# A change to a kernel

A Trainium2 kernel in Tile. Each change is traced through the code before it is run; then its result is given, and at the end why.

## The inputs

From the reference program:

~~~python
kernel_name = 'mk_gnn_resnorm_d1_gnn_r16_466f2a'
~~~

The reference program's inputs, by name, type and shape:

~~~text
x: float32 [3125, 128]
src: int32 [100000]
dst: int32 [100000]
edge_type_5: int32 [100000]
L0_gnn_W_Q: float32 [5, 8, 128, 16]
L0_gnn_W_K: float32 [5, 8, 128, 16]
L0_gnn_W_V: float32 [5, 8, 128, 16]
L0_gnn_attn_bias: float32 [5, 8]
L0_gnn_out_proj_w: float32 [128, 128]
L0_gnn_out_proj_b: float32 [128]
L0_gnn_ln_gamma: float32 [128]
L0_gnn_ln_beta: float32 [128]
~~~

## The kernel

This version passes the check below. Parts that the changes do not touch are left out, as marked.

~~~python
import math
from contextlib import ExitStack
import concourse.bass as bass
import concourse.tile as tile
from concourse import mybir
from concourse._compat import with_exitstack
from concourse.masks import make_identity
# ... lines 8 to 13 stand in the diff
PSUM = bass.MemoryType.PSUM
DRAM = bass.MemoryType.DRAM
P = 128
N = 3125
NT = 25
NP = NT * P
R = 5
HEADS = 8
HD = 16
H = 128
# ... lines 24 to 29 left out
SW = H + 2 * HEADS
J = 34
# ... lines 32 to 36 left out
GE = 512
T = GE // P
NGR = -(-E // GE)
HG = 99
HR = NGR - HG
G3 = 3
STEPS = [NGR % G3] + [G3] * (NGR // G3)
NST = len(STEPS)
G0 = [sum(STEPS[:k]) for k in range(NST + 1)]
AT = [(k, i) for k in range(NST) for i in range(STEPS[k])]
WN = 25
WR = WN * R
# ... lines 49 to 54 stand in the diff
SEG = 64
WIDE = GE + 2 * SEG
MW = WIDE + 2
MP = -(-MW // 64) * 64
OPEN = 2.0 ** -100
PADS = GE - SEG - (E - (NGR - 1) * GE) + (2 * HG - NGR) * (GE - SEG)
PW = H + HEADS
# ... lines 62 to 72 left out
B0 = [0] + [T * g + 1 for g in G0[1:-1]] + [NT0]
# ... lines 74 to 92 left out
):
# ... lines 94 to 101 left out
    n_bad = nc.values_load(n_bad_i[0:1, 0:1], min_val=0, max_val=1 << 22)
# ... lines 103 to 107 left out
def slack(b):
    n = min(P * b, N)
    e = E * n / N
    return int(5.0 * max(e * (1 - e / E), 0.0) ** 0.5) + 16 if 0 < n < N else 0
def full_at(b):
    last = P * E // N * (b + 1) + slack(b + 1)
    return -(-min(E, last) // GE) - 1 if b < NT - 1 else NGR - 1
def tiles_of(g):
    return -(-min(GE, E - g * GE) // P)
def block_of(g):
    return min(
        b for b in range(NT)
        if b == NT - 1 or P * E // N * (b + 1) - slack(b + 1) >= min(E, (g + 1) * GE)
# ... lines 121 to 123 left out
):
    nc = tc.nc
    def behind(gather, other):
        if other is not None:
            tc.add_manual_dep(
# ... lines 129 to 131 left out
                reason="leave",
# ... lines 133 to 135 left out
    dram = ctx.enter_context(tc.tile_pool(name="dram", bufs=1, space=DRAM))
    kv_d = dram.tile([((NT - 1) * P + 64) * R, KVW], F32, name="kv_d")
    q_d = dram.tile([NP * R * 3, H], BF16, name="q_d")
    key_d = dram.tile([NGR, GE], BF16, name="key_d")
# ... lines 140 to 147 left out
    first15 = keep("first15", [1, NGR * T], I32)
    oT = keep("oT", [P, N + WN])
# ... lines 150 to 164 left out
    load = pre.enter_context(tc.tile_pool(name="load", bufs=1))
    pps = pre.enter_context(tc.tile_pool(name="pps", bufs=1, space=PSUM))
    work = pre.enter_context(tc.tile_pool(name="work", bufs=2))
    zero = load.tile([P, GE], BF16, name="zero")
    nc.vector.memset(zero, 0.0)
    none = pps.tile([P, GE], F32, name="none", tag="pr", bufs=4)
    def busy(n):
        for _ in range(n):
# ... lines 173 to 180 left out
    at, step = T * G0[EARLY0 + 1] * P, T * G3 * P
# ... lines 182 to 187 left out
    def load_x(c0, c1, queue=nc.sync):
# ... lines 189 to 209 left out
    def load_rows(name, a, pad):
        t = load.tile([HG, 2, GE], I32, name=name)
        nc.vector.memset(t[:, 1, :], pad)
        nc.sync.dma_start(t[:, 0, :], a[: HG * GE].rearrange("(g i) -> g i", i=GE))
        nc.sync.dma_start(
            t[: HR - 1, 1, :], a[HG * GE : (NGR - 1) * GE].rearrange("(g i) -> g i", i=GE)
        )
        return t
    def last_row(t, a):
        rest = E - (NGR - 1) * GE
        nc.sync.dma_start(
            t[HR - 1 : HR, 1, :rest], a[(NGR - 1) * GE :].rearrange("(g i) -> g i", g=1)
        )
    mid = SEG + 1
    dst_w = load.tile([HG, 2, mid + GE + SEG], I32, name="dst_w")
    nc.vector.memset(dst_w[:, 1, :], FAR)
    nc.vector.memset(dst_w[:, 0, :mid], -1)
    def rows_of(first, n):
        return bass.AP(
            tensor=dst.tensor, offset=dst.offset + first * GE - mid, ap=[[GE, n], [1, mid + GE + SEG]]
# ... lines 230 to 232 left out
    dst_r = dst_w[:, :, mid : mid + GE]
# ... lines 234 to 238 left out
    nc.sync.dma_start(
        dst_w[0:1, 0, mid:], dst[: GE + SEG].rearrange("(g i) -> g i", g=1)
    )
    rest = E - (NGR - 1) * GE
    nc.sync.dma_start(
        dst_w[HR - 1 : HR, 1, : mid + rest],
        dst[(NGR - 1) * GE - mid :].rearrange("(g i) -> g i", g=1),
# ... lines 246 to 274 left out
    def lowest(i):
        if i == 0:
            nc.vector.memset(lo, 0.0)
        for b in range(i, NT - 1, 4):
            a, e = (full_at(b + j) + 1 if b + j < NT - 1 else NGR for j in range(2))
            if a < e:
                nc.vector.memset(lo[:, a:e], float(P * (b + 1)))
    def highest(i):
        for b in range(i, NT, 4):
            mine = [g for g in range(NGR) if block_of(g) == b]
            if mine:
                nc.vector.memset(hi[:, mine[0] : mine[-1] + 1], float(P * (b + 1) - 1))
    def clear(i):
        n = -(-(N + WN) // 4)
        nc.vector.memset(oT[:, i * n : min((i + 1) * n, N + WN)], 0.0)
# ... lines 290 to 295 left out
    def early_types():
        nc.vector.tensor_scalar(
            nkx, early_turned_up("early_typ", early_typ), -float(P), row_of,
# ... lines 299 to 304 left out
    def early_gather(n, leave=None):
        for _ in range(n):
# ... lines 307 to 309 left out
            behind(
# ... lines 311 to 316 left out
                leave,
            )
    early_gather(LEAD)
    def turn(b):
        tp = pps.tile([P, P], F32, name="tp", tag="tr", bufs=2)
        nc.tensor.transpose(tp, xn[:, b, :], ident)
        xT = work.tile([P, P], F32, name="xT", bufs=6)
        (nc.vector.tensor_copy if b == 0 else nc.scalar.copy)(xT, tp)
        return xT
    kv_to = wkv.rearrange("h r s (k d) -> h s r k d", d=HD)
    q_to = wq.rearrange("h r (k d) -> h r k d", d=HD)
    for n, d0 in enumerate(range(0, HD, 4)):
        if n == 2:
            xT = {b: turn(b) for b in range(2)}
        wp = pps.tile([P, 4, 2, R, HEADS], F32, name="wp", tag="pr", bufs=4)
        for d in range(4):
            nc.tensor.transpose(
                wp[:, d].rearrange("h s r k -> h (s r k)"), wn[:, d0 + d :: HD],
                ident[: 2 * R * HEADS, : 2 * R * HEADS],
            )
        for s in range(2):
            (nc.scalar.copy if n % 2 else nc.vector.tensor_copy)(
                kv_to[:, s, :, :, d0 : d0 + 4], wp[:, :, s].rearrange("h d r k -> h r k d")
            )
    held = {}
# ... lines 342 to 345 left out
    def query_weights(d0):
        wnq = held["wnq"]
        wp = pps.tile([P, 8, R, HEADS], F32, name="wpq", tag="wp", bufs=2)
        for d in range(8):
            nc.tensor.transpose(
                wp[:, d].rearrange("h r k -> h (r k)"), wnq[:, d0 + d :: HD],
                ident[: R * HEADS, : R * HEADS],
            )
        nc.scalar.copy(q_to[:, :, :, d0 : d0 + 8], wp.rearrange("h d r k -> h r k d"))
# ... lines 355 to 358 left out
    def begins():
        ends = load.tile([HG, 2, T + 1], F32, name="ends")
        nc.vector.tensor_copy(ends[:, :, :T], dst_r[:, :, ::P])
        nc.vector.tensor_copy(ends[:, :, T], dst_r[:, :, GE - 1])
        for s in range(2):
            n = HR if s else HG
            rows = pps.tile([P, HG, T], F32, name="rows", tag="wp", bufs=2)[0:1, :n]
            tails = pps.tile([P, HG], F32, name="tails", tag="tr", bufs=2)[0:1, :n]
            for t in range(T):
                nc.tensor.matmul(
                    rows[:, :, t], ends[:, s, t : t + 1], ident[:HG, :n], start=True, stop=True
                )
            nc.tensor.matmul(tails, ends[:, s, T:], ident[:HG, :n], start=True, stop=True)
# ... lines 372 to 378 stand in the diff
            marks.append(nc.vector.tensor_copy(lrf[:, 0, g], tails))
            if s:
                at = NTILE - 1 - HG * T
                nc.vector.tensor_copy(lrf[:, 0, NGR - 1 :], lr)
                nc.vector.tensor_tensor(
                    last, lrf[:, 0, NGR - 1 :],
                    rows.rearrange("o g t -> o (g t)")[:, at : at + 1], op=ALU.subtract,
                )
        nc.vector.memset(first15[:, NTILE:], 0)
# ... lines 388 to 395 left out
    def spills():
        nc.vector.scalar_tensor_tensor(
            gap[:, 1:], gap[:, 1:], float(R), nkey[:, T - 1, : NGR - 1],
# ... lines 399 to 427 left out
    def lanes():
# ... lines 429 to 435 left out
        nc.vector.scalar_tensor_tensor(
            rsum, five, -float(R), rsum, op0=ALU.is_gt, op1=ALU.mult
# ... lines 438 to 442 left out
    def table(b, xT):
# ... lines 444 to 447 left out
        for n, (c0, c1) in enumerate(((0, 4), (4, 8), (8, 10))):
            pr = pps.tile([P, 4, H], F32, name="pr", tag="pr", bufs=4)
            nc.tensor.matmul(
                pr[:, : c1 - c0, :], xT, wf[:, c0:c1, :], start=True, stop=True
# ... lines 452 to 457 left out
            done = (c0, c1) if b == NT - 1 else (0, c1)
            if b == NT - 1 or c1 == 2 * R:
                nc.sync.dma_start(
                    rows[:, done[0] * H : done[1] * H],
                    kvs[:n_, done[0] : done[1]].rearrange("p s h -> p (s h)"),
                )
    kvrow = load.tile([HG, 2, GE], F32, name="kvrow")
    keyr = load.tile([HG, 2, GE], F32, name="keyr")
    near = load.tile([HG, 2, T], F32, name="near")
    typr = load.tile([HG, 2, GE], F32, name="typr")
    def keys_a():
# ... lines 469 to 471 left out
        for s in range(2):
            nc.vector.tensor_scalar(
                keyr[:, s, :], dst_r[:, s, :], basef[:, s : s + 1], float(R),
                op0=ALU.subtract, op1=ALU.mult,
            )
        nc.vector.tensor_copy(near, keyr[:, :, ::P])
# ... lines 478 to 481 left out
    def keys_b():
        nc.vector.tensor_tensor(keyr, keyr, typ_r, op=ALU.add)
        keyb = load.tile([HG, 2, GE], BF16, name="keyb")
        nc.vector.tensor_tensor(
            keyb.rearrange("g s (t i) -> g (s t) i", i=P),
            keyr.rearrange("g s (t i) -> g (s t) i", i=P),
            near.rearrange("g s t -> g (s t)")[:, :, None].to_broadcast([HG, 2 * T, P]),
# ... lines 489 to 491 left out
    def keys_c():
        nc.vector.scalar_tensor_tensor(
            kvrow.rearrange("g s i -> g (s i)"), src_r.rearrange("g s i -> g (s i)"), float(R),
# ... lines 495 to 522 left out
    def put_typ(ep, s, r):
        n = HR if s else HG
        mark = nc.vector.tensor_scalar(
            shut[:, r, s * HG * T : (s * HG + n) * T],
            ep[:, :n].rearrange("p g t -> p (g t)"), float(r), SHUT,
# ... lines 528 to 531 left out
    srt = load.tile([HG, 2, GE], BF16, name="srt")
    def sorted_rows():
        nc.vector.tensor_tensor(
            srt[:, :, : GE - 1], dst_r[:, :, : GE - 1], dst_r[:, :, 1:], op=ALU.is_gt
        )
    def count_rows():
        nc.vector.tensor_reduce(vio[:HG, 0:1], srt[:, :, : GE - 1], AX.XY, ALU.add)
    def short_rows():
        nc.vector.tensor_tensor(
            srt[:, :, : GE - SEG], dst_r[:, :, : GE - SEG], dst_r[:, :, SEG:], op=ALU.is_equal
        )
    def count_short():
        nc.vector.tensor_reduce(vio[:HG, 1:2], srt[:, :, : GE - SEG], AX.XY, ALU.add)
    def wide_ends():
        nc.vector.tensor_tensor(lrf[:, 1, :], lrf[:, 0, :], frf, op=ALU.subtract)
        nc.vector.tensor_scalar(
            lrf[:, 1, :], lrf[:, 1, :], float(WN - 1), None, op0=ALU.is_gt, op1=ALU.add,
# ... lines 549 to 562 left out
    def short_tiles():
# ... lines 564 to 567 left out
        nc.vector.tensor_scalar(
            spans, spans, float(QN - 1), None, op0=ALU.is_gt, op1=ALU.add,
            accum_out=vio[:HG, 6:7],
        )
    def short_end():
        nc.vector.tensor_scalar(
            vio[0:1, 7:8], last, float(QN - 1), None, op0=ALU.is_gt
        )
    def checks():
# ... lines 577 to 579 left out
        nc.vector.tensor_scalar_add(n_bad_i, vio[0:1, 0:1], -float(PADS + 1))
# ... lines 581 to 588 left out
    def late_x():
        load_x(20, NT - 1)
        nc.sync.dma_start(xn[: N - full, NT - 1, :], x[full:])
    side = {
# ... lines 593 to 613 left out
        22: [lambda: spot(0)],
    }
    def store_rows(b, q3):
        nc.sync.dma_start(
            q_d[b * P * R * 3 : (b + 1) * P * R * 3, :].rearrange("(p c) h -> p (c h)", c=3 * R),
            q3.rearrange("p r s h -> p (r s h)"),
        )
    first_q = 4
    live = {}
    def groups(k):
        return range(G0[k], G0[k + 1]) if 0 <= k < NST else ()
    def starts(table, a, b, engine):
        _, at = nc.values_load_multi_w_load_instructions(
# ... lines 627 to 633 stand in the diff
    SPE, ACTE = mybir.EngineType.SP, mybir.EngineType.Activation
    def fetch_keys(k):
        n = B0[k + 1] - B0[k]
        live["kt", k] = kt = ahead.tile([3 * QR, TB * P], BF16, name="kt", bufs=1)
        keys = key_d.rearrange("g e -> (g e)")[B0[k] * P : B0[k + 1] * P]
        nc.sync.dma_start(kt[:, : n * P], keys.partition_broadcast(3 * QR))
    def spot(k):
        n = (B0[k + 1] - B0[k]) * P
        hot = ahead.tile([3 * QR, TB * P], BF16, name="hot", bufs=1)
        kt = live.pop(("kt", k))
        for a in range(0, n, T * P):
            b = min(a + T * P, n)
            if n - b == P:
                b = n
            made = nc.vector.tensor_scalar(
                hot[:, a:b], kt[:, a:b], row_in[: 3 * QR], None, op0=ALU.is_equal
            )
            if b == n:
                break
        live["hot", k] = hot
# ... lines 654 to 663 stand in the diff
        nc.tensor.transpose(tp, xn[:, b, :], ident)
        made["xt", b] = xt = work.tile([P, P], F32, name="xT", bufs=6)
        nc.scalar.copy(xt, tp)
        made["q3", b] = work.tile([P, R, 3, H], BF16, name="q3", tag="kvs", bufs=4)
    def product_q(b, c0, c1):
        n_ = c1 - c0
        pr = pps.tile([P, 4, H], F32, name="pr", tag="pr", bufs=4)
        nc.tensor.matmul(pr[:, :n_], made["xt", b], wq[:, c0:c1, :], start=True, stop=True)
        made["pr", b, c0] = pr[:, :n_]
        nc.scalar.copy(made["q3", b][:, c0:c1, 0, :], pr[:, :n_])
    def parts_q(b, c0, c1):
        pr, q3 = made["pr", b, c0], made["q3", b][:, c0:c1]
# ... lines 676 to 680 left out
    for b in range(NT):
        if b + 2 < NT:
            xT[b + 2] = turn(b + 2)
        table(b, xT.pop(b))
        for f in side.get(b, ()):
# ... lines 686 to 692 left out
    for n, (b, c0, c1) in enumerate(halves):
# ... lines 694 to 696 left out
        for h in halves[max(n - 1, 0) : n] + (halves[-1:] if n == len(halves) - 1 else []):
            parts_q(*h)
            if h[1]:
                store_rows(h[0], made["q3", h[0]])
# ... lines 701 to 713 left out
    ps = ctx.enter_context(tc.tile_pool(name="ps", bufs=1, space=PSUM))
    late = kv_tile("kv_late", KVB - KVA)
    mid = ps.tile([P, 4 * P], F32, name="mid")
    qe = ps.tile([P, T * G3, H], F32, name="qe")
    fin = ps.tile([P, 4 * P], F32, name="fin")
    flow = ctx.enter_context(tc.tile_pool(name="flow", bufs=2))
    def place(k):
        at = k % KVB
        return (early, at * T * G3) if at < KVA else (late, (at - KVA) * T * G3)
    def runs(a, b):
        out_ = []
        for q in range(a, b):
# ... lines 726 to 728 left out
            if out_ and out_[-1][0] is kv and out_[-1][2] == at:
# ... lines 730 to 734 left out
    assert max(early_at) < NST - 1
    tiles = [
# ... lines 737 to 740 left out
        for k in range(NST)
    ]
    issued = []
    def gather(leave=None, n=1):
        for q in sum(tiles, [])[len(issued) :][: max(n, 0)]:
            ((kv, at, _),) = runs(q, q + 1)
            behind(
# ... lines 748 to 753 left out
                leave,
            )
            issued.append(q)
    def point(k, j, leave):
        at = k + (j + 1) / POINTS
        at += KV_LEAD - (KV_LEAD - KV_LOW) * min(max(at / (NST - 3), 0.0), 1.0)
        whole = min(int(at), NST)
        n = sum(len(t) for t in tiles[:whole])
        if whole < NST:
            n += int((at - whole) * len(tiles[whole]) + 1e-6)
        gather(leave, n - len(issued))
    def turn_q(b):
        tp = mid[:, 3 * P :]
# ... lines 767 to 773 stand in the diff
            live["q3", b] = flow.tile([P, R, 3, H], BF16, name="q3", bufs=2)
        pr = fin[:, : (c1 - c0) * H].rearrange("p (c h) -> p c h", h=H)
        nc.tensor.matmul(pr, live["xT", b], wq[:, c0:c1, :], start=True, stop=True)
        live["pr", b, c0] = pr, live["q3", b][:, c0:c1], c1 - c0
    def first_part(b, c0):
        pr, q3, n = live["pr", b, c0]
        nc.scalar.copy(q3[:, :, 0, :], pr)
    def remainder(b, c0):
        pr, q3, n = live.pop(("pr", b, c0))
        nc.vector.tensor_tensor(pr, pr, q3[:, :, 0, :], op=ALU.subtract)
        live["rem", b, c0] = pr, q3
    def second_part(b, c0):
        rem, q3 = live["rem", b, c0]
        nc.scalar.copy(q3[:, :, 1, :], rem)
# ... lines 788 to 790 left out
    def store_q(b):
        live.pop(("xT", b))
        store_rows(b, live.pop(("q3", b)))
    def fetch_masks(k):
        live["mk", k] = mk = flow.tile([L3, MW], BF16, name="mk", bufs=2)
        for i, g in enumerate(groups(k)):
# ... lines 797 to 799 left out
    def spread_q(k):
        hot, qw = live.pop(("hot", k)), live.pop(("qw", k))
        n = B0[k + 1] - B0[k]
        dest = [qe[:, j, :] for j in range(min(n, T * G3))]
        if k == 0:
            live["qe0"] = qe0 = fin[:, :H]
            dest = [qe0] + dest
        for j in range(n):
            spread = nc.tensor.matmul(
                dest[j], hot[:, j * P : (j + 1) * P], qw[:, j, :], start=True, stop=True
            )
        return spread
    def heads(a):
        return a.rearrange("p g (k d) -> p g k d", d=HD)
    def products(k, c0=0, c1=None):
        a, b = B0[k] + c0, B0[k + 1] if c1 is None else B0[k] + c1
# ... lines 816 to 822 left out
        for kv, c0, c1 in runs(a, b):
            m = n + c1 - c0
            made = nc.vector.tensor_tensor(
# ... lines 826 to 828 left out
        return made
    def piece(k, g):
        n = len(groups(k))
        c0, c1 = T * g, min(T * (g + 1), B0[k + 1] - B0[k])
        a, b = B0[k] + c0, B0[k] + c1
        made = products(k, c0, c1)
        lg = qe[:, c0, : (b - a) * HEADS].rearrange("p (t k) -> p t k", k=HEADS)
        m = 0
        for kv, d0, d1 in runs(a, b):
            summed = nc.vector.tensor_reduce(
                lg[:, m : m + d1 - d0], heads(kv[:, d0:d1, :H]), AX.X, ALU.add
            )
            m += d1 - d0
        into = lanes_of(k).rearrange("p (u j) r k -> p j u r k", u=T)
        closed(into[:, g + 1 : g + 2, : b - a], lg, a)
        if b - a < T:
            nc.vector.memset(lanes_of(k)[:SEG, (T - 1) * (G3 + 1) + n], 0.0)
        return made, summed
    def lanes_of(k):
        if ("lx", k) not in live:
            live["lx", k] = flow.tile([P, T * (G3 + 1), R, HEADS], F32, name="lx", bufs=2)
        return live["lx", k]
# ... lines 851 to 857 stand in the diff
            ),
            shut[:, :, q0 : q0 + n].rearrange("p r n -> p n r")[:, :, :, None].to_broadcast(
                [P, n, R, HEADS]
            ).rearrange("p (g u) r k -> p g u r k", g=m),
            op=ALU.add,
        )
    def logits(k):
        n = len(groups(k))
        lx = lanes_of(k)
        into = lx.rearrange("p (u j) r k -> p j u r k", u=T)
        a, m = max(B0[k], 1), B0[k + 1] - max(B0[k], 1)
        if k == 0:
            l0 = spare[:, T * G3 :]
            ((kv, c0, c1),) = runs(0, 1)
            nc.vector.tensor_reduce(l0, heads(kv[:, c0:c1, :H]), AX.X, ALU.add)
            closed(into[:, 0:1, T - 1 :], l0, 0)
            nc.vector.memset(lx[P - SEG :, (T - 2) * (G3 + 1)], 0.0)
        lg = spare[:, :m]
        n = 0
        for kv, c0, c1 in runs(a, B0[k + 1]):
            made = nc.vector.tensor_reduce(
                lg[:, n : n + c1 - c0], heads(kv[:, c0:c1, :H]), AX.X, ALU.add
            )
            n += c1 - c0
        live["lg", k] = lg
        return made
    def closed_lanes(k):
        n, lg, lx = len(groups(k)), live.pop(("lg", k)), live["lx", k]
# ... lines 886 to 896 stand in the diff
            lanes_of(k + 1)
            new, old = (
                live["lx", j].rearrange("p (u j) r k -> p u j (r k)", u=T)[:, T - 2 :]
                for j in (k + 1, k)
            )
            nc.scalar.copy(new[:, :, 0], old[:, :, n])
        del live["lx", k]
    def turned_lanes(k, c, p, w, t, j):
        n = len(groups(k))
        j += (t + T - 1) % T * (G3 + 1)
        nc.tensor.transpose(
            live["lt", k][: n * LANES, c : c + w],
# ... lines 909 to 911 left out
    def backward_masks(k):
        n = len(groups(k)) * LANES
        at = live["lt", k][:n, SEG + WIDE :]
        nc.scalar.copy(at, live["mk", k][:n, 2:].bitcast(F32))
        live["mb", k] = at.bitcast(BF16)
    def turn_logits(k):
# ... lines 918 to 920 left out
        turned_lanes(k, 2 * SEG + GE, 0, SEG, 0, 1)
    def early_places(k):
        e = early_at[k]
        live["diag"] = at = flow.tile([P, R * P], F32, name="diag", bufs=1)
        nc.scalar.activation(at, wide_at, AF.Abs, bias=nkx[:, e : e + 1], scale=1.0)
        nc.scalar.activation(at, at, AF.Relu, bias=1.0, scale=-1.0)
    def early_turn(k, lt):
        e, at = early_at[k], live.pop("diag")
        for c0, c1 in ((0, GE), (GE, R * P)):
            nc.tensor.matmul(lt[:, c0:c1], xg[:, e, :], at[:, c0:c1], start=True, stop=True)
        live["xr"] = flow.tile([P, R * P], F32, name="xr", bufs=1)
    def early_turned(lt):
        nc.scalar.copy(live["xr"], lt[:, : R * P])
    def early_rows(k):
        xr = live.pop("xr")
        live["rows"] = rows = mid[:, P : 3 * P]
        for r in range(R):
            nc.tensor.matmul(
                rows, xr[:, r * P : (r + 1) * P], wkv[:, r].rearrange("h s c -> h (s c)"),
                start=(r == 0), stop=(r == R - 1),
            )
    def early_keep(k):
        ((kv, c0, _),) = runs(B0[k + 1] - 1, B0[k + 1])
        nc.scalar.copy(kv[:, c0, :], live.pop("rows"))
    def scans(k):
        n = len(groups(k)) * LANES
        mk, lt = live.pop(("mk", k)), live["lt", k][:n, SEG : SEG + WIDE]
        live["run", k] = run = flow.tile([L3, WIDE], F32, name="run", bufs=1)
        there = nc.vector.tensor_tensor_scan(
            run[:n], mk[:n, 1 : WIDE + 1], lt, -BIG, op0=ALU.add, op1=ALU.max
        )
        masks = live.pop(("mb", k), mk[:n, 2:])
        back = nc.vector.tensor_tensor_scan(
            run[:n, SEG:][:, ::-1], masks[:, SEG:][:, ::-1], run[:n, SEG:][:, ::-1],
            -BIG, op0=ALU.add, op1=ALU.max,
        )
        return there, back
    def less_max(k):
# ... lines 959 to 965 stand in the diff
    def exps(k):
        n = len(groups(k)) * LANES
        ls = live["ls", k]
        nc.scalar.activation(ls[:n], ls[:n], AF.Exp, scale=-0.25)
    def turn_exps(k):
        n = len(groups(k))
# ... lines 972 to 980 left out
    def weights(k):
        n = T * len(groups(k))
        live["wv", k] = wv = flow.tile([P, T * G3, PW], F32, name="wv")
        return nc.scalar.copy(wv[:, :n, H:], live["ex", k])
    def weigh(k, g0=0, g1=None):
        a, b = T * g0, T * (len(groups(k)) if g1 is None else g1)
        wv, ex = live["wv", k], live["ex", k]
        kv, at = place(k)
        return nc.vector.tensor_tensor(
            heads(wv[:, a:b, :H]), heads(kv[:, at + a : at + b, H:]),
            ex[:, a:b, :, None].to_broadcast([P, b - a, HEADS, HD]), op=ALU.mult,
        )
    def places(g):
        k, i = AT[g]
        if k == NST - 1:
            at = end_slot()[:, i * T * WR :][:, : T * WR].rearrange("p (t w) -> p t w", t=T)
        else:
            at = flow.tile([P, T, WR], F32, name="at", bufs=5)
# ... lines 999 to 1005 left out
    def sums(g):
        k, i = AT[g]
        pp = live.get(("total", k, i))
        if pp is None:
            pp = total(k)[:, i]
        at, wv = live.pop(("at", g)), live["wv", k]
# ... lines 1012 to 1025 left out
    def both(k):
        if ("both", k) not in live:
            live["both", k] = ps.tile([P, G3 * (PW + HEADS + WN)], F32, name="both")
# ... lines 1029 to 1031 left out
    def norm(k):
        n, pp = len(groups(k)), total(k)
        tot = live["both", k][:, G3 * PW : G3 * (PW + HEADS)].rearrange("p (g c) -> p g c", g=G3)[:WR, :n]
        begun = nc.vector.tensor_scalar_add(tot, pp[:WR, :n, H:PW], 1e-12)
        den = flow.tile([WR, G3, HEADS], F32, name="den", bufs=1)[:, :n]
        nc.vector.reciprocal(den, tot)
        o5 = flow.tile([WR, G3, H], F32, name="o5", bufs=1)
        ended = nc.vector.tensor_tensor(
            o5[:, :n].rearrange("p g (k d) -> p g k d", d=HD),
            pp[:WR, :n, :H].rearrange("p g (k d) -> p g k d", d=HD),
            den[:, :, :, None].to_broadcast([WR, n, HEADS, HD]),
            op=ALU.mult,
        )
        live["o5", k] = o5
        live.pop(("both", k))
        return begun, ended
    def last_norm(pp, tot, i):
        n = pp.shape[1]
        if i == 0:
            live["den"] = flow.tile([WR, G3, HEADS], F32, name="den", bufs=1)
            live["o5", NST - 1] = flow.tile([WR, G3, H], F32, name="o5", bufs=1)
        den, o5 = live["den"][:, i : i + n], live["o5", NST - 1][:, i : i + n]
# ... lines 1054 to 1061 left out
    def last_nodes(room, i, at):
        for j, f in enumerate(at, i):
            nodes = room[:, (j - i) * WN : (j - i + 1) * WN]
            nc.tensor.matmul(nodes, live["o5", NST - 1][:, j], rsum[:WR], start=True, stop=True)
        for j, f in enumerate(at, i):
            nc.scalar.copy(oT[:, bass.ds(f, WN)], room[:, (j - i) * WN : (j - i + 1) * WN])
    def relations(k):
        o5 = live.pop(("o5", k))
        live["nodes", k] = nodes = mid[:, : G3 * WN].rearrange("p (g w) -> p g w", g=G3)
        for i, g in enumerate(groups(k)):
            nc.tensor.matmul(nodes[:, i], o5[:, i], rsum[:WR], start=True, stop=True)
    def by_node(k):
        for i, f in enumerate(starts(first, G0[k], G0[k + 1], ACTE)):
            nc.scalar.copy(oT[:, bass.ds(f, WN)], live["nodes", k][:, i])
    def end_slot():
        kv, at = place(NST - 4)
# ... lines 1078 to 1082 left out
    def lifted(b):
        n = min(P, N - b * P)
# ... lines 1085 to 1087 left out
    def project(b):
        n = min(P, N - b * P)
# ... lines 1090 to 1097 left out
    def pair():
        return flow.tile([P, 2, nc.vector.BN_AGGR_DIM], F32, name="mv", bufs=4)
    def moments(mv, h, n):
        stats = flow.tile([P, nc.vector.BN_STATS_DIM], F32, name="stats")
        nc.vector.bn_stats(stats[:n], h)
        nc.vector.bn_aggr(mv[:n], stats[:n])
    def shifted(b):
        n = min(P, N - b * P)
        if ("mv", b) not in live:
            live["mv", b] = pair()
            nc.vector.memset(live["mv", b], 0.0)
        xb = xn[:, b, :]
        nc.vector.tensor_tensor(xb[:n], xb[:n], beta_t[:n], op=ALU.add)
    def residual(b):
        n = min(P, N - b * P)
        xb = xn[:, b, :]
        if b >= NT - len(ends):
            xb = ends[b - NT + len(ends)]
        h = flow.tile([P, H], F32, name="h", bufs=1)
        nc.vector.tensor_tensor(h[:n], live.pop(("pj", b))[:n], xb[:n], op=ALU.add)
        moments(live["mv", b][:, 0, :], h[:n], n)
        live["h", b] = h
    def roots(b, c0=0, c1=2, last=False):
        sd = flow.tile([P, 2], F32, name="sd")
        if last:
            nc.scalar.activation(
                sd[:, c0:c1], live["mv", b][:, c0:c1, 1], AF.Sqrt, bias=eps_t, scale=1.0
            )
            live["sd", b] = sd, c0, c1, True
            return
        nc.scalar.activation(
            sd[:, c0:c1], live["mv", b][:, c0:c1, 1], AF.Ln, bias=eps_t, scale=1.0
        )
        nc.scalar.activation(sd[:, c0:c1], sd[:, c0:c1], AF.Exp, bias=newton_t, scale=-0.5)
        live["sd", b] = sd, c0, c1, False
    def norms(b):
        sd, c0, c1, last = live.pop(("sd", b))
        mv = live["mv", b]
        near = flow.tile([P, 2], F32, name="near")[:, c0:c1]
        sd_ = sd[:, c0:c1]
        if last:
            nc.vector.reciprocal(sd_, sd_)
        else:
            nc.vector.scalar_tensor_tensor(
                near, mv[:, c0:c1, 1], LN_EPS, sd_, op0=ALU.add, op1=ALU.mult
            )
            nc.vector.scalar_tensor_tensor(near, near, -1.0, sd_, op0=ALU.mult, op1=ALU.mult)
            nc.vector.scalar_tensor_tensor(
                sd_, near, 3.0 * NEWTON**2, sd_, op0=ALU.add, op1=ALU.mult
            )
        if b < NT and c0 == 0:
            n = min(P, N - b * P)
            h = live.pop(("h", b))
            nc.vector.scalar_tensor_tensor(
                h[:n], h[:n], mv[:n, 0, 0:1], gamma_t[:n], op0=ALU.subtract, op1=ALU.mult
            )
            y = flow.tile([P, H], F32, name="y")
            nc.vector.scalar_tensor_tensor(
                y[:n], h[:n], sd[:n, 0:1], xn[:n, b, :], op0=ALU.mult, op1=ALU.add
            )
            if ("mv", b + 1) not in live:
                live["mv", b + 1] = pair()
                nc.vector.memset(live["mv", b + 1], 0.0)
            nxt = live["mv", b + 1]
            moments(nxt[:, 1, :], y[:n], n)
            live["y", b] = y
        if b and c1 == 2:
            n = min(P, N - (b - 1) * P)
            z = flow.tile([P, H], F32, name="z")
            nc.vector.tensor_scalar(
                z[:n], live.pop(("y", b - 1))[:n], mv[:n, 1, 0:1], sd[:n, 1:2],
                op0=ALU.subtract, op1=ALU.mult,
            )
            live["z", b - 1] = z
    def store_z(b):
        n = min(P, N - b * P)
# ... lines 1174 to 1176 left out
        if m < n:
            nc.scalar.dma_start(out[b * P + m : b * P + n, :], z[m:n, :])
    done_at = {b: AT[full_at(b)][0] + 2 for b in range(NT)}
    for b in range(1, NT):
        done_at[b] = max(done_at[b], done_at[b - 1] + 2)
    begun = max(b for b in range(NT) if done_at[b] < NST)
    block_at = {k: b for b, k in done_at.items() if b < begun}
# ... lines 1184 to 1190 stand in the diff
    q_at = {k: b for b, k in q_from.items()}
    gather(n=len(tiles[0]))
    assert len(marks) >= len(tiles[1]) + len(tiles[2])
    for leave in marks[: len(tiles[1]) + len(tiles[2])]:
        gather(leave)
    fetch_rows(0)
    fetch_rows(1)
    fetch_masks(0)
    fetch_masks(1)
    spread_q(0)
    spot(1)
    fetch_keys(2)
    fetch_rows(2)
    def take(k):
        if k + 2 < NST:
            fetch_masks(k + 2)
        if k + 3 < NST:
            fetch_keys(k + 3)
            fetch_rows(k + 3)
    def half(k):
# ... lines 1211 to 1221 stand in the diff
        def sum_next():
# ... lines 1223 to 1308 stand in the diff
            load_lift()
        if rooted:
            store_z(rooted - 1)
    k = NST - 1
    rest = [begun, begun + 1, begun + 2]
    g = list(groups(k))
    assert rest[-1] == NT - 1 and done_at[begun - 1] < k - 1 and done_at[begun] < k
    assert full_at(rest[1]) < G0[k] and len(g) == G3 and len(issued) == NTILE - EARLY
    assert k not in early_at and not {k, k - 1} & set(block_at)
    assert not {k, k - 1, k - 2, k - 3} & set(q_at)
    ahead_g = list(groups(k - 1))
    live["lt", k] = lt = ps.tile([P, T * GE // 2], F32, name="lt")
    for i in range(G3 - 1):
        piece(k, i)
    weigh(k - 1)
    norm(k - 2)
    piece(k, G3 - 1)
    for _ in range(2):
        nc.tensor.matmul(
            lt[:, :GE], ident, wq[:, : GE // H, :], start=True, stop=True
# ... lines 1329 to 1333 left out
    relations(k - 2)
    by_node(k - 2)
    sums(ahead_g[1])
    places(g[0])
    scans(k)
    sums(ahead_g[2])
    for _ in range(2):
# ... lines 1341 to 1343 left out
    less_max(k)
    exps(k)
    shifted(begun)
    residual(begun)
    turn_exps(k)
    weights(k)
# ... lines 1350 to 1352 left out
    live["total", k, G3 - 1] = lt[:, :PW]
    for i in range(G3):
        weigh(k, i, i + 1)
    sums(g[0])
    places(g[2])
    norm(k - 1)
    for b in rest[1:]:
        lifted(b)
        shifted(b)
    roots(begun, last=True)
    sums(g[1])
    relations(k - 1)
    by_node(k - 1)
    norms(begun)
# ... lines 1367 to 1381 left out
    last_norm(lt[:, None, :PW], lt[:WR, None, PW : PW + HEADS], n)
    project(rest[1])
    last_nodes(mid[:, P:], 0, f[:n])
    last_nodes(lt[:, GE:], n, f[n:])
    residual(rest[1])
    roots(rest[1], last=True)
    project(rest[2])
    norms(rest[1])
    store_z(begun)
    residual(rest[2])
    roots(rest[2], last=True)
    norms(rest[2])
    store_z(rest[1])
    roots(NT, 1, 2, last=True)
    norms(NT)
# ... lines 1397 to 1415 left out
):
    nc = tc.nc
    const = ctx.enter_context(tc.tile_pool(name="const", bufs=1))
    dram = ctx.enter_context(tc.tile_pool(name="dram", bufs=1, space=DRAM))
    ps = ctx.enter_context(tc.tile_pool(name="ps", bufs=1, space=PSUM))
# ... lines 1421 to 1432 left out
    load = load_ctx.enter_context(tc.tile_pool(name="load", bufs=1))
# ... lines 1434 to 1449 left out
    nc.scalar.dma_start(x_t[: N - full, NT - 1, :], x[full:])
# ... lines 1451 to 1466 left out
    before = const.tile([P, P], F32, name="before")
    nc.vector.tensor_scalar(before, step_i, 0.0, None, op0=ALU.is_gt)
# ... lines 1469 to 1477 left out
    nc.vector.scalar_tensor_tensor(
        pay[:, :, 0], typ_t, float(NP), src_t, op0=ALU.mult, op1=ALU.add
    )
    nc.vector.scalar_tensor_tensor(
        pay[:, :, 1], typ_t, float(NP), dst_t, op0=ALU.mult, op1=ALU.add
    )
    def scatter(table, group):
        for j in range(C):
            st = nc.gpsimd.indirect_dma_start(
                out=table[:, :],
# ... lines 1488 to 1499 left out
    def rank_by_digit(n_values):
# ... lines 1501 to 1503 left out
        with tc.For_i(0, n_values, 1):
            nc.vector.tensor_scalar(here, digit, value, None, op0=ALU.is_equal)
            nc.vector.tensor_tensor_scan(run, ones_c, here, 0.0, op0=ALU.mult, op1=ALU.add)
            both = ps.tile([P, 2], F32, name="small", tag="small", bufs=2)
# ... lines 1508 to 1531 left out
    def transposed(in_, name):
        t = ps.tile([P, P], F32, name=name, tag="tr", bufs=2)
# ... lines 1534 to 1536 left out
    with tc.tile_pool(name="proj", bufs=2) as proj:
# ... lines 1538 to 1552 left out
        for i in range(NT):
            xT = proj.tile([P, P], F32, name="xT")
            nc.vector.tensor_copy(xT, transposed(x_t[:, i, :], "xT_ps"))
# ... lines 1556 to 1558 left out
            for n, (b0, b1) in enumerate(((0, 4), (4, 7), (7, 11), (11, 15))):
                pr = ps.tile([P, 4, H], F32, name="pr", bufs=3)
                nc.tensor.matmul(pr[:, : b1 - b0, :], xT, w[:, b0:b1, :], start=True, stop=True)
# ... lines 1562 to 1574 left out
    with tc.tile_pool(name="hist", bufs=2) as hist:
# ... lines 1576 to 1580 left out
        table = ps.tile([P, P], F32, name="table", tag="acc")
        for g in range(NG):
# ... lines 1583 to 1590 left out
            for j in range(J):
                nc.tensor.matmul(
                    table,
# ... lines 1594 to 1599 left out
        nc.vector.tensor_copy(n_edges, table)
        ends = ps.tile([P, 2, P], F32, name="ends", tag="acc")
# ... lines 1602 to 1612 left out
        nc.vector.tensor_scalar_add(last_i, last, float(EP))
# ... lines 1614 to 1621 left out
    with tc.tile_pool(name="flow", bufs=2) as flow:
        old = None
        for g in range(NG):
            j0 = g * J
            q = flow.tile([P, J, QW], F32, name="q")
            kv = flow.tile([P, J, KVW], F32, name="kv")
# ... lines 1628 to 1637 left out
            st = flow.tile([P, J, SW], F32, name="st")
# ... lines 1639 to 1642 left out
            lg = flow.tile([P, J, HEADS], F32, name="lg")
            nc.vector.tensor_reduce(
                lg, q[:, :, :H].rearrange("p j (k d) -> p j k d", k=HEADS), AX.X, ALU.add
            )
            nc.vector.tensor_tensor(lg, lg, q[:, :, H:], op=ALU.add)
            for k in range(HEADS):
                nc.vector.tensor_tensor_scan(
                    m[:, :, k],
                    rs,
                    lg[:, :, k],
                    0.0 if old is None else old[:, J - 1, H + HEADS + k : H + HEADS + k + 1],
# ... lines 1654 to 1657 left out
            ex = flow.tile([P, 2, J, HEADS], F32, name="ex")
            nc.vector.tensor_tensor(ex[:, 1], lg, m, op=ALU.subtract)
            if old is None:
                nc.vector.memset(ex[:, 0, 0, :], 0.0)
            else:
                nc.vector.tensor_tensor(
                    ex[:, 0, 0, :], old[:, J - 1, H + HEADS :], m[:, 0, :], op=ALU.subtract
# ... lines 1665 to 1682 left out
            for c in range(H + HEADS):
                k = c // HD if c < H else c - H
                nc.vector.tensor_tensor_scan(
# ... lines 1686 to 1688 left out
                    0.0 if old is None else old[:, J - 1, c : c + 1],
# ... lines 1690 to 1693 left out
            old = st
        nc.vector.tensor_copy(trail, old[:, J - 1, :])
    with tc.tile_pool(name="carry", bufs=1) as carry:
# ... lines 1697 to 1700 left out
        same = carry.tile([P, P], F32, name="same")
# ... lines 1702 to 1730 left out
        came = ps.tile([P, H + HEADS], F32, name="came", tag="acc")
# ... lines 1732 to 1749 left out
        new = carry.tile([P, SW], F32, name="new")
        nm = new[:, H + HEADS :]
# ... lines 1752 to 1757 left out
        for t, a, n in ((new, got, 0), (add, came, 1)):
# ... lines 1759 to 1767 left out
        nc.vector.tensor_tensor(new[:, : H + HEADS], new[:, : H + HEADS], add, op=ALU.add)
        nc.gpsimd.indirect_dma_start(
            out=states[:, :],
            out_offset=bass.IndirectOffsetOnAxis(ap=end_i, axis=0),
            in_=new,
            in_offset=None,
        )
    with tc.tile_pool(name="node", bufs=3) as node:
# ... lines 1776 to 1784 left out
        for i in range(NT):
# ... lines 1786 to 1809 left out
            pj = ps.tile([P, H], F32, name="pj", tag="pr", bufs=3)
# ... lines 1811 to 1821 left out
            n = min(P, N - i * P)
# ... lines 1823 to 1837 left out
def kernel(**inputs):
# ... lines 1839 to 1849 left out
    args.append(nc.dram_tensor("out_0", (N, H), F32, kind="ExternalOutput").ap())
# ... lines 1851 to 1854 left out
~~~

## The check

Each version is built for the chip and then run in the instruction-level simulator with its race detector on. The run must end, and the outputs must be finite and agree with the reference within bounds. A version can fail by a data race, a semaphore race, a deadlock, NaN or inf, wrong values, a read of memory that it has not written, or a refusal by the build. The simulator fills memory that was never written with NaN and refuses most reads of bytes that still belong to an earlier tile. Tile gives a tile its slot at its first write; tiles of one tag take their slots in the order in which the code first writes them, while other ready work may be reordered; a deadlock over slots is found when the kernel is built. The race detector takes semaphore waits and drains, with what follows from them, as order. Queue order serves between TensorE's matmuls and transposes, except in the row-tile case below; on another engine it does not order a compute instruction's write after an earlier compute instruction's read, whatever the distance. It also counts as data races, when nothing orders them, two engines on one PSUM bank and 32-partition quadrant, reads included; two matmuls from different row tiles of one tiling mode into one bank and quadrant; and two Pool instructions in which different Q7 cores both read or both write the same 16 partitions, the cores being counted from each operand's start partition. A wait on an engine's compute instruction covers its earlier compute instructions. Most reads of SBUF or PSUM bytes last written under another tensor's name are refused, padding included.

## Change 1, to the kernel above

~~~diff
--- before.py
+++ after.py
@@ -8,6 +8,7 @@
 F32 = mybir.dt.float32
 BF16 = mybir.dt.bfloat16
 I32 = mybir.dt.int32
+U8 = mybir.dt.uint8
 AF = mybir.ActivationFunctionType
 ALU = mybir.AluOpType
 AX = mybir.AxisListType
@@ -49,6 +50,7 @@
 RH = 3
 QN = 8
 QR = QN * R
+ROWB = 2 * H
 NTILE = -(-E // P)
 LANES = R * HEADS
 L3 = G3 * LANES
@@ -372,7 +374,7 @@
             g = slice(s * HG, s * HG + n)
             nc.vector.tensor_scalar_mul(
                 first15[:, s * HG * T : (s * HG + n) * T], rows.rearrange("o g t -> o (g t)"),
-                float(R * 3),
+                float(R * 3 * ROWB),
             )
             marks.append(nc.vector.tensor_copy(first[:, g], rows[:, :, 0]))
             nc.vector.tensor_copy(frf[:, g], rows[:, :, 0])
@@ -627,7 +629,7 @@
             table[0:1, a:b],
             engines=[engine],
             min_val=0,
-            max_val=(N - 1) * (R * 3 if table is first15 else 1),
+            max_val=(N - 1) * (R * 3 * ROWB if table is first15 else 1),
             skip_runtime_bounds_check_because="destinations are nodes",
         )
         return at
@@ -654,10 +656,12 @@
         return made
     def fetch_rows(k):
         live["qw", k] = qw = ahead.tile([3 * QR, TB, H], BF16, name="qw", bufs=3)
-        for a in range(B0[k], B0[k + 1], T):
-            b = min(a + T, B0[k + 1])
-            for j, f in enumerate(starts(first15, a, b, SPE)):
-                nc.sync.dma_start(qw[:, a + j - B0[k], :], q_d[bass.ds(f, 3 * QR), :])
+        bytes_ = q_d.rearrange("n h -> (n h)").bitcast(U8)
+        for j, f in enumerate(starts(first15, B0[k], B0[k + 1], SPE)):
+            nc.sync.dma_start(
+                qw[:, j, :].bitcast(U8),
+                bytes_[bass.ds(f, 3 * QR * ROWB)].rearrange("(p h) -> p h", h=ROWB),
+            )
     made = {}
     def turned_q(b):
         tp = pps.tile([P, P], F32, name="tp", tag="tr", bufs=2)
@@ -767,7 +771,7 @@
         nc.tensor.transpose(tp, xn[:, b, :], ident)
         live["tp", b] = tp
     def turned(b):
-        live["xT", b] = xT = flow.tile([P, P], F32, name="xTq", bufs=1)
+        live["xT", b] = xT = flow.tile([P, P], F32, name="xTq", bufs=2)
         nc.scalar.copy(xT, live.pop(("tp", b)))
     def queries(b, c0, c1):
         if c0 == 0:
@@ -851,7 +855,7 @@
     spare = qe[:, 2 * T, : (T * G3 + 1) * HEADS].rearrange("p (t k) -> p t k", k=HEADS)
     def closed(a, lg, q0):
         n, m = lg.shape[1], a.shape[1]
-        nc.vector.tensor_tensor(
+        return nc.vector.tensor_tensor(
             a,
             lg[:, :, None, :].to_broadcast([P, n, R, HEADS]).rearrange(
                 "p (g u) r k -> p g u r k", g=m
@@ -886,11 +890,12 @@
         into = lx.rearrange("p (u j) r k -> p j u r k", u=T)
         a, m = max(B0[k], 1), lg.shape[1]
         if m == T * n:
-            closed(into[:, 1 : n + 1], lg, a)
+            made = closed(into[:, 1 : n + 1], lg, a)
         else:
             closed(into[:, 1:n], lg[:, : T * (n - 1)], a)
-            closed(into[:, n : n + 1, : T - 1], lg[:, T * (n - 1) :], a + T * (n - 1))
+            made = closed(into[:, n : n + 1, : T - 1], lg[:, T * (n - 1) :], a + T * (n - 1))
             nc.vector.memset(lx[:SEG, (T - 1) * (G3 + 1) + n], 0.0)
+        return made
     def pass_on(k):
         n = len(groups(k))
         if k + 1 < NST:
@@ -959,7 +964,7 @@
         n = len(groups(k)) * LANES
         lt, run = live.pop(("lt", k)), live.pop(("run", k))
         live["ls", k] = ls = flow.tile([L3, GE], F32, name="ls", bufs=1)
-        nc.vector.scalar_tensor_tensor(
+        return nc.vector.scalar_tensor_tensor(
             ls[:n], run[:n, SEG : SEG + GE], floor[:n], lt[:n, 2 * SEG : 2 * SEG + GE],
             op0=ALU.max, op1=ALU.subtract,
         )
@@ -1184,7 +1189,7 @@
     q_from = {}
     for b in range(first_q, NT):
         q = T * min(g for g in range(NGR) if min(block_of(g) + 1, NT - 1) >= b)
-        q_from[b] = max(k for k in range(NST) if B0[k] <= q) - 6
+        q_from[b] = max(k for k in range(NST) if B0[k] <= q) - 7
     for b in range(NT - 2, first_q - 1, -1):
         q_from[b] = min(q_from[b], q_from[b + 1] - 2)
     assert q_from[first_q] >= 0
@@ -1211,11 +1216,11 @@
         if k - 1 in q_at:
             return q_at[k - 1], 0, RH
         return (q_at[k - 2], RH, R) if k - 2 in q_at else (None, 0, 0)
-    weighted = None
+    lt = None
     for k in range(NST - 1):
         new, old = k >= 1, k >= 2
-        q0, (q, c0, c1), (q1, d0, _) = q_at.get(k), half(k), half(k - 1)
-        done, rooted = block_at.get(k), block_at.get(k - 1)
+        q0, (q, c0, c1), (q1, d0, d1) = q_at.get(k), half(k), half(k - 1)
+        done, summed_up, rooted = (block_at.get(k - i) for i in range(3))
         place_g, sum_g = list(groups(k - 1)), list(groups(k - 1))
         def place_next():
             return places(place_g.pop(0)) if place_g else None
@@ -1223,86 +1228,86 @@
             if sum_g:
                 sums(sum_g.pop(0))
         soon, near = k + 2 in early_at, k + 1 in early_at
-        if q1 is not None:
-            second_part(q1, d0)
         if near:
             early_turned(lt)
-        live["lt", k] = ps.tile([P, T * GE // 2], F32, name="lt")
+        live["lt", k] = lt = ps.tile([P, T * GE // 2], F32, name="lt")
         backward_masks(k)
-        if new:
-            weighted = weights(k - 1)
         place_next()
-        if near:
-            early_rows(k + 1)
-        if soon:
-            early_places(k + 2)
+        if q1 is not None:
+            first_part(q1, d0)
         if k < NST - 2:
             point(k - 1, 6, products(k))
-            point(k - 1, 7, weighted)
-            point(k - 1, 8, logits(k))
-            closed_lanes(k)
+            point(k - 1, 7, logits(k))
+            point(k - 1, 8, closed_lanes(k))
         else:
             places(G0[k])
             for g in range(G3 - 1):
                 piece(k, g)
             made, summed = piece(k, G3 - 1)
-            point(k - 1, 6, made)
-            point(k - 1, 7, weighted)
+            point(k - 1, 7, made)
             point(k - 1, 8, summed)
         turn_logits(k)
+        kept = spread_q(k + 1)
+        if old:
+            for j, leave in enumerate(norm(k - 2)):
+                point(k - 1, 9 + j, leave)
+        else:
+            point(k - 1, 10, kept)
+        if summed_up is not None:
+            residual(summed_up)
+        if old:
+            relations(k - 2)
+        if soon:
+            early_places(k + 2)
+        if near:
+            early_rows(k + 1)
+        if q0 is not None:
+            turn_q(q0)
+        if q1 is not None:
+            remainder(q1, d0)
+        if k + 2 < NST:
+            point(k, 0, spot(k + 2))
+        if rooted is not None:
+            norms(rooted)
+        if q1 is not None:
+            second_part(q1, d0)
+        if new:
+            weights(k - 1)
+        placed = place_next()
+        pass_on(k)
+        if near:
+            early_keep(k + 1)
+        point(k, 1, weigh(k - 1) if new else placed)
+        sum_next()
+        for j, leave in enumerate(scans(k)):
+            point(k, 2 + j, leave)
+        place_next()
+        sum_next()
+        if old:
+            by_node(k - 2)
+        if q0 is not None:
+            turned(q0)
+        point(k, 4, less_max(k))
         if q1 is not None:
             third_part(q1, d0)
-            if d0:
-                store_q(q1)
-        kept = spread_q(k + 1)
-        point(k - 1, 9, kept)
-        point(k - 1, 10, weigh(k - 1) if new else kept)
-        if old:
-            for j, leave in enumerate(norm(k - 2)):
-                point(k, j, leave)
-            relations(k - 2)
-        if rooted is not None:
-            norms(rooted)
-        pass_on(k)
-        place_next()
-        if near:
-            early_keep(k + 1)
-        if old:
-            by_node(k - 2)
+        if done is not None:
+            shifted(done)
         sum_next()
-        if q is not None:
-            queries(q, c0, c1)
-            first_part(q, c0)
-        for j, leave in enumerate(scans(k)):
-            point(k, 2 + j, leave)
-        sum_next()
+        exps(k)
         if k == done_at[begun]:
             project(begun)
         if done is not None:
             project(done)
-        lt = live["lt", k]
-        less_max(k)
-        exps(k)
-        if q0 is not None:
-            turn_q(q0)
-        placed = place_next()
-        if q0 is not None:
-            turned(q0)
-        if k + 2 < NST:
-            point(k, 4, spot(k + 2))
-        point(k, 5, placed)
-        if done is not None:
-            shifted(done)
-        if q is not None:
-            remainder(q, c0)
-        if done is not None:
-            residual(done)
         if soon:
             early_turn(k + 2, lt)
         turn_exps(k)
-        sum_next()
-        if done is not None:
-            roots(done)
+        if q is not None:
+            queries(q, c0, c1)
+        if summed_up is not None:
+            roots(summed_up)
+        point(k, 5, None)
+        if q1 is not None and d0:
+            store_q(q1)
         take(k)
         if k == NST - 2:
             weights(k)
~~~

### Trace

1. The hunks in order.
 - `U8` and `ROWB = 2 * H = 256` are added.
 - `first15` is scaled by `R * 3 * ROWB = 3840` instead of 15, and the bound in `starts` follows.
 - `fetch_rows` reads `q_d` as flat bytes, with one `starts` call per step instead of one per T tiles.
 - `xTq` goes from one buffer to two.
 - `closed`, `closed_lanes` and `less_max` now return their instruction.
 - `q_from` moves from `- 6` to `- 7`.
 - The main loop is reordered: `q1` work, `weights`, `norm`, `relations`, `by_node`, `residual`, `roots`, `norms`, `store_q`, and the gather points.

2. Byte offsets. `float(R * 3 * ROWB)` is 5 * 3 * 256 = 3840. The largest product is 3124 * 3840 = 11,996,160, below 2^24 = 16,777,216, so VectorE's fp32 arithmetic is exact; the Trainium skill gives 2^24 as that limit. `first15` is I32. The zero fill past `NTILE` stays zero. Other users of `first15`: the printed ones are `begins`, the memset and `starts`; lines 388 to 395 are left out. The `max_val` agrees with the data.

3. Shapes. `q_d` is [NP*15, 128] bf16, so a row is 256 bytes. Flat bf16 has 3200*15*128 = 6,144,000 elements; as U8 it has 12,288,000. A slice is 3*QR*ROWB = 120*256 = 30,720 bytes, since QR = 8*5 = 40. The last start plus the slice is 12,026,880, inside. `(p h) -> p h` gives [120, 256]. `qw[:, j, :]` is [120, 128] bf16; bitcast to U8 gives [120, 256]. Both sides are U8, so no cast is needed on the SP queue. The tile and its name are unchanged, and `[3*QR, TB, H]` keeps its space. Is a DRAM bitcast tracked as the same tensor? The view comes from `q_d` itself, so it names the same tile.

4. Registers. The old loop loaded up to T = 4 values at a time; the new one loads B0[k+1]-B0[k], at most 13 for step 0 or 12 otherwise, in one `starts`. The printed ACTE use loads at most 3. Does SP hold 13 live registers? The bound on the register file is not on the page; each value is used once and in order. In exchange the byte offset needs no multiplication, since `bass.ds(f, ...)` on a unit-step byte array has scale 1. This remains a small open risk.

5. `queries(q, …)` ordering. `half(k)` names q_at[k-1] with (0, RH) and q_at[k-2] with (RH, R). `q0 = q_at[k]` runs `turn_q` and `turned` in step k. At k = s: turned. At s+1: `queries(q,0,3)` near the end. At s+2: `half(k-1)` gives q1 = b, d0 = 0, so `first_part`, `remainder`, `second_part`, `third_part` run; then `queries(q,3,5)` late. At s+3: q1 with d0 = 3, the parts, then `store_q`. Previously the second half was also stored at s+3.

6. Keys of `live`. `remainder` pops ("pr", b, c0) after `first_part` read it: both in the same step, in that order. `second_part` reads ("rem"), and `third_part` (lines 788 to 790) follows. `pr` is `fin[:, :n*H]`, with up to 384 columns. `queries` at the end of step s+1 writes it; readers in s+2 finish with `third_part` before the next `queries`. Is anything else in `fin` touched meanwhile? `live["qe0"]` uses `fin[:, :H]` only at k = 0 in `spread_q`, before the loop. `products(0)` reads it in step 0. `project` lines are left out; they may use `fin`, or `mid`. If `project(done)` writes a part of `fin` in the same step as `pr`, the span of `pr` is now longer across the step boundary, but `project` comes after `third_part` and before `queries`. `live["pj"]` however is now read by `residual(summed_up)` in step k+1, after `queries` of step k. If `pj` sits in `fin[:, :H*3]`, it would be overwritten.

7. That question, with the printed names. `fin` is [P, 512]; `queries` takes columns 0 to 383 for three, 0 to 255 for two. Column 384 on, which `queries` does not take, is 128 columns, the size of one `pj`. `mid` splits as 0 to 127 for `nodes` (75 columns), 128 to 383 for `rows`, 384 on for `tp`. So `pj` of 128 columns likely takes one such quarter region, which is what the layout of quarter regions suggests. In the tail `project(rest[1])` is followed by `residual(rest[1])` before `project(rest[2])`. In the loop, `project(begun)` precedes `project(done)` when k is `done_at[begun]`; `residual(begun)` runs in the tail. Would both be live? With `done_at` spaced by at least 2, and `block_at` keeping only b < begun, `done` is None at that k. The step before, k-1, has no done either, so `summed_up` is clear. The residual of the last done at k-2 or earlier ran by k-1. No overlap.

8. `h`, bufs = 1: `residual(summed_up)` in step d+1 creates it; `roots(summed_up)` late in d+1; `norms(rooted)` in d+2, where `rooted = block_at.get(k-2)`, pops it. The next `residual` comes at d+3 at the earliest, since blocks are 2 apart. `norms` of d+2 is before that. `shifted(done)` at d+2 creates `mv`[b+1] if missing, before which `norms(rooted)` at d+2 has created it: same key, same `pair()`. `shifted` adds `beta_t` to `xn` of b, after `turn_q` of b long before; `project` order with `shifted` touches other tiles.

9. Tail. `rest = [begun, …]`: `norms(begun)` needs `mv`[begun] filled by `norms(begun-1)`. The assertion gives `done_at[begun-1] < k-1` with k = NST-1, so done_at ≤ NST-3, and the rooted step is ≤ NST-1. If it is exactly NST-3, `rooted` would be at NST-1, outside the loop `range(NST - 1)`. Then `norms(begun-1)` would never run, `h` and `y` would remain, and the new lag of two needs done_at ≤ NST-4. The printed assertion `not {k, k - 1} & set(block_at)` does not exclude NST-3.

10. Numbers. E's definition is left out; G3 = 3, HG = 99. rows NGR lie between 100 and 198. With E = 100000, NGR = 196, NST = 66, STEPS[0] = 1. `slack(b)` near the end: b = 23, n = 2944, e = 94208, 5*sqrt(94208*0.0579) = 369, plus 16 is 385. `full_at(22)`: last = 4096*23 + 385 = 94593, 185 tiles rounded up, minus 1, gives 184; AT[184]: (184-1)//3+1 = 62, so done_at is 64. `full_at(21)`: 90112+ about 488 = 90600, 177-1 = 176, k = 59, done 61. `full_at(23)`: 98304 + 5*sqrt(98304*.01696)=204+16, 98524, 193-1 = 192, k = 64, done 66. Hence begun = 22 at 64 = NST-2, and begun-1 = 21 at 61 = NST-5. Its `rooted` step is 63, inside the loop's last index 64; `store_z(rooted-1)` follows there. `done_at[begun] < k` holds: 64 < 65. `q_at` must avoid 62 to 65, and moving earlier by one only helps; `q_from[4] >= 0` is asserted: block 4 is first needed where `block_of(g) + 1 >= 4`, near g = 24, step about 8, so 8 - 7 = 1, then the 2-step spacing chain may lower it; average spacing is 8 groups, near 2.67 steps, so the chain binds little.

11. Store before fetch. `store_q` at s+3 now precedes `take(k)`, whose `fetch_rows(k+3)` reads `q_d`; with q_from at K-7, the store is at K-4 and the first fetch of step K is in `take(K-3)`. The trace is ordered, and Tile tracks DRAM RAW. `q3` has two buffers; with blocks 2 apart, b is created at s+1, and stored at s+3; b+1 is created at s+3 by `queries`, before `store_q(q1)` in code order, which is two live tiles: fits.

12. `xTq`: b's xT is read by `queries(q,3,5)` in s+2, late; b+1's `turned` runs in s+2, before it. With one buffer that would wait on itself; with two it fits. The pop in `store_q` at s+3 is bookkeeping only.

13. PSUM moves. `relations(k-2)` writes `mid[:, :75]` before `by_node`; `early_rows` then `early_keep` use columns 128 to 383; `turn_q` uses 384 on, `turned` reads it. One-tile bank deps are serialized by Tile. `norm(k-2)` pops `both`, read before `sum_next` allocates the next total (at most one buffer): `norm` precedes the sums of k-1. `o5` (bufs 1) is read by `relations` in the same step. `spread_q(k+1)` overwrites `qe` after `closed_lanes` read `spare`. `ex` and `wv` of k-1: `weights` precedes `weigh`, which precedes sums. `point(k, 5, None)` is accepted by `behind`.

14. Weighing. Bytes, lifetimes and two-slot tiles close. The riskiest new access is the `norms` chain delayed by a step, closed by `done_at` 61 under a likely E. Open risks are SP registers and the unseen `project` bank. A pass is expected.

Verdict before the run: it passes the check (chance of passing: 76 in 100).

### Result

The version passed the check.

## Why change 1 passed

A near version deadlocked:

~~~text
DeadlockException: Deadlock detected!
Tile xTq_2845 (needed by I-2846, InstTensorCopy from kernel.py::775) is waiting for a slot of tag 'xTq' (without tag= or offset=, a tile's tag is its name) of pool 'flow' (bufs=1); all of that tag's slots are held by xTq_2450.
If the tiles on a line above must be live at the same time, raise bufs= for their tag or give some of them another tag.
  line 1856, in kernel: with tile.TileContext(nc) as tc:
~~~

From that version to this one:

~~~diff
--- before.py
+++ after.py
@@ -772,5 +772,5 @@
         live["tp", b] = tp
     def turned(b):
-        live["xT", b] = xT = flow.tile([P, P], F32, name="xTq", bufs=1)
+        live["xT", b] = xT = flow.tile([P, P], F32, name="xTq", bufs=2)
         nc.scalar.copy(xT, live.pop(("tp", b)))
     def queries(b, c0, c1):
~~~

The easiest place to break was the tag `xTq`. In the new order, `turned(q0)` comes before `queries(q, c0, c1)` within a step. Where two entries of `q_at` are two steps apart, which `q_from[b + 1] - 2` enforces as the minimum, block b is turned at step s. At step s+2, `turned` writes block b+1's `xTq` first. Only later does `queries`, with the `(q_at[k - 2], RH, R)` that `half(k)` gave at the top of the step, read block b's `live["xT", b]` for the second half.

With one slot, the new tile's first write waits for the old tile's release, and here, where the path runs under `tc.manual_schedule()`, that release depends on a read held behind it. The line that keeps this right is `name="xTq", bufs=2`.

The near version had `bufs=1`. The message says `xTq_2845`, needed by I-2846, a copy from `kernel.py::775`, waits while `xTq_2450` holds every slot. Counted from the hunk header, line 775 is `nc.scalar.copy(xT, live.pop(("tp", b)))`. The message does not name the read that holds the slot; the only printed reader of `live["xT", b]` is the matmul in `queries`, whose second-half call comes later in the step.

Before the change, `queries` stood ahead of `turned`, so one slot sufficed. The deciding rule is the stated behaviour of Tile, that a slot is given at first write, in code order within a tag, together with the order that `tc.manual_schedule()` fixes on each engine in this kernel. The deadlock message fits it: the instruction that needs the slot is the copy that first writes the tile.

On a chip. No chip run of this version is shown, and a pass in the simulator leaves that open.

The trace in hindsight. The forecast was right. Step 12 decided it, though step 14 ranked the `norms` chain as riskiest.

Step 4 is false: "at most 13 for step 0". `STEPS[0]` is at most 2, so step 0 has at most 4*2+1 = 9 tiles, and 5 under step 10's own E.

Step 10 is false: "near g = 24, step about 8, so 8 - 7 = 1". With that E, 12288 - 535 = 11753, so g = 22, q = 88, and 12k - 7 <= 88 gives k = 7. `q_from[first_q]` is then 0, with no margin.

Step 11 is false in its "two live tiles": `queries` only calls `tile()` for `q3`, and the first write is `first_part` at s+4, after the store at s+3, so the slots fit all the same.

Step 7 guessed the left-out place of `pj`, and step 10 guessed E. The pass settles, for this build and simulator, the SP registers, the `project` bank and the assertions.

To carry over. When a reorder in a software-pipelined loop moves a tile's next write ahead of the last read of its predecessor under the same tag, count the tiles live at that write in code order and compare the count with that tag's `bufs`.
